# Moving two PSUM evacuations from the Scalar to the Vector engine in the steady loop, and reordering the Tensor and Scalar engine steps around them

A Trainium2 kernel in raw Bass, reviewed for correctness before it was run.

## The reference

~~~python
import numpy as np
import jax
import jax.numpy as jnp
def _softmax(x, axis=-1):
    return jax.nn.softmax(x, axis=axis)
def _gelu(x):
    return jax.nn.gelu(x, approximate=True)
def _silu(x):
    return jax.nn.silu(x)
def _sigmoid(x):
    return jax.nn.sigmoid(x)
def _layernorm(x, axis=-1, eps=1e-05):
    m = jnp.mean(x, axis=axis, keepdims=True)
    v = jnp.var(x, axis=axis, keepdims=True)
    return (x - m) / jnp.sqrt(v + eps)
def _scatter_add(tgt, idx, src, axis=0):
    return tgt.at[idx].add(src)
def _segment_sum(src, seg, n):
    return jax.ops.segment_sum(src, seg, n)
kernel_name = 'mk_lm_tower_d1_tok_ids256_r4_a9478b'
def setup_inputs(seed: int=0):
    np.random.seed(seed)
    _w = jnp.asarray
    def _rec_inputs():
        import jax
        import jax.numpy as jnp
        _rk = jax.random.key(seed)
        x = jax.random.randint(jax.random.fold_in(_rk, 1), (128, 128), 0, 100001, jnp.int32)
        return x
    x = _rec_inputs()
    def _L0_tok_setup():
        import jax, jax.numpy as jnp
        import numpy as np
        NUM_ITEMS = 25000
        D = 64
        FOURIER_DIM = 64
        VISIT_DIM = 24
        RESIDUAL_SCALE = 0.1
        LN_EPS = 1e-05
        def _layer_norm(x, gamma, beta):
            mu = jnp.mean(x, axis=-1, keepdims=True)
            var = jnp.mean(jnp.square(x - mu), axis=-1, keepdims=True)
            return (x - mu) * jax.lax.rsqrt(var + LN_EPS) * gamma + beta
        key = jax.random.key(seed)
        ks = jax.random.split(key, 12)
        item_ids = jax.random.randint(ks[0], (128, 512), 0, NUM_ITEMS + 1)
        emb_table = 0.02 * jax.random.normal(ks[1], (NUM_ITEMS + 1, D), dtype=jnp.float32)
        emb_table = emb_table.at[0].set(0.0)
        geo_table = jax.random.normal(ks[2], (NUM_ITEMS + 1, FOURIER_DIM), dtype=jnp.float32)
        visit_table = jax.random.uniform(ks[3], (NUM_ITEMS + 1, VISIT_DIM), dtype=jnp.float32)
        def xavier(k, fan_in, fan_out):
            lim = np.sqrt(6.0 / (fan_in + fan_out))
            return jax.random.uniform(k, (fan_in, fan_out), jnp.float32, -lim, lim)
        w_item = xavier(ks[4], D, D)
        b_item = jnp.zeros((D,), jnp.float32)
        w_geo = xavier(ks[5], FOURIER_DIM, D)
        b_geo = jnp.zeros((D,), jnp.float32)
        w_visit = xavier(ks[6], VISIT_DIM, D)
        b_visit = jnp.zeros((D,), jnp.float32)
        w_fuse = xavier(ks[7], 3 * D, D)
        b_fuse = jnp.zeros((D,), jnp.float32)
        ln_gamma = jnp.ones((D,), jnp.float32)
        ln_beta = jnp.zeros((D,), jnp.float32)
        return dict(item_ids=item_ids, emb_table=emb_table, geo_table=geo_table, visit_table=visit_table, w_item=w_item, b_item=b_item, w_geo=w_geo, b_geo=b_geo, w_visit=w_visit, b_visit=b_visit, w_fuse=w_fuse, b_fuse=b_fuse, ln_gamma=ln_gamma, ln_beta=ln_beta)
    _L0_tok_all = _L0_tok_setup()
    _L0_tok_in = {k: v for k, v in _L0_tok_all.items() if k in ('emb_table', 'geo_table', 'visit_table', 'w_item', 'b_item', 'w_geo', 'b_geo', 'w_visit', 'b_visit', 'w_fuse', 'b_fuse', 'ln_gamma', 'ln_beta')}
    del _L0_tok_all
    def _L0_attn_setup():
        import jax, jax.numpy as jnp
        import numpy as np
        DIM = 64
        HEADS = 4
        HEAD_DIM = DIM // HEADS
        SCALE = HEAD_DIM ** (-0.5)
        key = jax.random.key(seed)
        ks = jax.random.split(key, 9)
        B, N, C = (2, 1024, DIM)
        x = jax.random.normal(ks[0], (B, N, C), dtype=jnp.float32)
        lim = np.sqrt(6.0 / (C + C)).astype(np.float32)
        def w(k):
            return jax.random.uniform(k, (C, C), dtype=jnp.float32, minval=-lim, maxval=lim)
        return {'x': x, 'Wq': w(ks[1]), 'bq': jnp.zeros((C,), jnp.float32), 'Wk': w(ks[2]), 'bk': jnp.zeros((C,), jnp.float32), 'Wv': w(ks[3]), 'bv': jnp.zeros((C,), jnp.float32), 'Wo': w(ks[4]), 'bo': jnp.zeros((C,), jnp.float32)}
    _L0_attn_all = _L0_attn_setup()
    _L0_attn_in = {k: v for k, v in _L0_attn_all.items() if k in ('Wq', 'bq', 'Wk', 'bk', 'Wv', 'bv', 'Wo', 'bo')}
    del _L0_attn_all
    def _L0_ffn_setup():
        import jax, jax.numpy as jnp
        import numpy as np
        B, S, D = (8, 1024, 64)
        H = 4 * D
        CAPACITY = 0.5
        key = jax.random.key(seed)
        ks = jax.random.split(key, 6)
        x = jax.random.normal(ks[0], (B, S, D), dtype=jnp.float32)
        attention_mask = jnp.zeros((B, 1, 1, S), dtype=jnp.float32)
        wr = jax.random.normal(ks[1], (D, 1), dtype=jnp.float32) * 0.02
        br = jnp.zeros((1,), dtype=jnp.float32)
        w1 = jax.random.normal(ks[2], (D, H), dtype=jnp.float32) * 0.02
        b1 = jnp.zeros((H,), dtype=jnp.float32)
        w2 = jax.random.normal(ks[3], (H, D), dtype=jnp.float32) * 0.02
        b2 = jnp.zeros((D,), dtype=jnp.float32)
        return {'x': x, 'attention_mask': attention_mask, 'wr': wr, 'br': br, 'w1': w1, 'b1': b1, 'w2': w2, 'b2': b2}
    _L0_ffn_all = _L0_ffn_setup()
    _L0_ffn_in = {k: v for k, v in _L0_ffn_all.items() if k in ('attention_mask', 'wr', 'br', 'w1', 'b1', 'w2', 'b2')}
    del _L0_ffn_all
    return {'x': x, 'L0_tok_emb_table': _L0_tok_in['emb_table'], 'L0_tok_geo_table': _L0_tok_in['geo_table'], 'L0_tok_visit_table': _L0_tok_in['visit_table'], 'L0_tok_w_item': _L0_tok_in['w_item'], 'L0_tok_b_item': _L0_tok_in['b_item'], 'L0_tok_w_geo': _L0_tok_in['w_geo'], 'L0_tok_b_geo': _L0_tok_in['b_geo'], 'L0_tok_w_visit': _L0_tok_in['w_visit'], 'L0_tok_b_visit': _L0_tok_in['b_visit'], 'L0_tok_w_fuse': _L0_tok_in['w_fuse'], 'L0_tok_b_fuse': _L0_tok_in['b_fuse'], 'L0_tok_ln_gamma': _L0_tok_in['ln_gamma'], 'L0_tok_ln_beta': _L0_tok_in['ln_beta'], 'L0_attn_Wq': _L0_attn_in['Wq'], 'L0_attn_bq': _L0_attn_in['bq'], 'L0_attn_Wk': _L0_attn_in['Wk'], 'L0_attn_bk': _L0_attn_in['bk'], 'L0_attn_Wv': _L0_attn_in['Wv'], 'L0_attn_bv': _L0_attn_in['bv'], 'L0_attn_Wo': _L0_attn_in['Wo'], 'L0_attn_bo': _L0_attn_in['bo'], 'L0_ffn_attention_mask': _L0_ffn_in['attention_mask'], 'L0_ffn_wr': _L0_ffn_in['wr'], 'L0_ffn_br': _L0_ffn_in['br'], 'L0_ffn_w1': _L0_ffn_in['w1'], 'L0_ffn_b1': _L0_ffn_in['b1'], 'L0_ffn_w2': _L0_ffn_in['w2'], 'L0_ffn_b2': _L0_ffn_in['b2']}
def reference(x, L0_tok_emb_table, L0_tok_geo_table, L0_tok_visit_table, L0_tok_w_item, L0_tok_b_item, L0_tok_w_geo, L0_tok_b_geo, L0_tok_w_visit, L0_tok_b_visit, L0_tok_w_fuse, L0_tok_b_fuse, L0_tok_ln_gamma, L0_tok_ln_beta, L0_attn_Wq, L0_attn_bq, L0_attn_Wk, L0_attn_bk, L0_attn_Wv, L0_attn_bv, L0_attn_Wo, L0_attn_bo, L0_ffn_attention_mask, L0_ffn_wr, L0_ffn_br, L0_ffn_w1, L0_ffn_b1, L0_ffn_w2, L0_ffn_b2):
    import jax
    import jax.numpy as jnp
    def _L0_tok_ref(item_ids, emb_table, geo_table, visit_table, w_item, b_item, w_geo, b_geo, w_visit, b_visit, w_fuse, b_fuse, ln_gamma, ln_beta):
        import jax, jax.numpy as jnp
        import numpy as np
        NUM_ITEMS = 25000
        D = 64
        FOURIER_DIM = 64
        VISIT_DIM = 24
        RESIDUAL_SCALE = 0.1
        LN_EPS = 1e-05
        def _layer_norm(x, gamma, beta):
            mu = jnp.mean(x, axis=-1, keepdims=True)
            var = jnp.mean(jnp.square(x - mu), axis=-1, keepdims=True)
            return (x - mu) * jax.lax.rsqrt(var + LN_EPS) * gamma + beta
        gelu = lambda x: jax.nn.gelu(x, approximate=False)
        safe_ids = jnp.clip(item_ids, 0, emb_table.shape[0] - 1)
        item_emb = emb_table[safe_ids]
        fourier_feat = geo_table[safe_ids]
        visit_feat = visit_table[safe_ids]
        item_h = gelu(item_emb @ w_item + b_item)
        geo_h = gelu(fourier_feat @ w_geo + b_geo)
        visit_h = gelu(visit_feat @ w_visit + b_visit)
        cat = jnp.concatenate([item_h, geo_h, visit_h], axis=-1)
        fused = _layer_norm(gelu(cat @ w_fuse + b_fuse), ln_gamma, ln_beta)
        valid_mask = (item_ids != 0)[..., None].astype(fused.dtype)
        fused = fused * valid_mask
        return item_emb + RESIDUAL_SCALE * fused
    def _L0_attn_ref(x, Wq, bq, Wk, bk, Wv, bv, Wo, bo):
        import jax, jax.numpy as jnp
        import numpy as np
        DIM = 64
        HEADS = 4
        HEAD_DIM = DIM // HEADS
        SCALE = HEAD_DIM ** (-0.5)
        B, N, C = x.shape
        x = jnp.clip(x, -10000.0, 10000.0)
        def heads(t):
            return t.reshape(B, N, HEADS, HEAD_DIM).transpose(0, 2, 1, 3)
        q = heads((x @ Wq.T + bq).astype(jnp.float32))
        k = heads((x @ Wk.T + bk).astype(jnp.float32))
        v = heads((x @ Wv.T + bv).astype(jnp.float32))
        attn = jnp.einsum('bhnd,bhmd->bhnm', q, k) * SCALE
        attn = jax.nn.softmax(attn, axis=-1)
        out = jnp.einsum('bhnm,bhmd->bhnd', attn, v)
        out = out.transpose(0, 2, 1, 3).reshape(B, N, C)
        out = out.astype(jnp.bfloat16).astype(jnp.float32)
        return out @ Wo.T + bo
    def _L0_ffn_ref(x, attention_mask, wr, br, w1, b1, w2, b2):
        import jax, jax.numpy as jnp
        import numpy as np
        B, S, D = (8, 1024, 64)
        H = 4 * D
        CAPACITY = 0.5
        b, s, d = x.shape
        weights = (jnp.einsum('bsd,do->bso', x, wr) + br)[..., 0]
        k = max(1, int(CAPACITY * s))
        kk = k - 1 if k > 1 else 1
        _, idx = jax.lax.top_k(weights, k)
        sel_idx = idx[:, :kk]
        sel = jnp.take_along_axis(x, sel_idx[:, :, None], axis=1)
        h = jax.nn.gelu(jnp.einsum('bkd,dh->bkh', sel, w1) + b1)
        y = jnp.einsum('bkh,hd->bkd', h, w2) + b2
        w_sel = jnp.take_along_axis(weights, sel_idx, axis=1)
        y = y * w_sel[..., None]
        batch_idx = jnp.arange(b)[:, None]
        processed = jnp.zeros_like(x).at[batch_idx, sel_idx].set(y)
        return processed + x
    h = _L0_tok_ref(x, L0_tok_emb_table, L0_tok_geo_table, L0_tok_visit_table, L0_tok_w_item, L0_tok_b_item, L0_tok_w_geo, L0_tok_b_geo, L0_tok_w_visit, L0_tok_b_visit, L0_tok_w_fuse, L0_tok_b_fuse, L0_tok_ln_gamma, L0_tok_ln_beta)
    h = h + _L0_attn_ref(_layernorm(h, axis=-1), L0_attn_Wq, L0_attn_bq, L0_attn_Wk, L0_attn_bk, L0_attn_Wv, L0_attn_bv, L0_attn_Wo, L0_attn_bo)
    h = h + _L0_ffn_ref(_layernorm(h, axis=-1), L0_ffn_attention_mask, L0_ffn_wr, L0_ffn_br, L0_ffn_w1, L0_ffn_b1, L0_ffn_w2, L0_ffn_b2)
    return h
_drawn_inputs = setup_inputs
def setup_inputs(seed=0):
    import zlib
    import numpy as np
    out = dict(_drawn_inputs(seed))
    spreads = {'L0_tok_b_item': (0.0, 0.1),
     'L0_tok_b_geo': (0.0, 0.1),
     'L0_tok_b_visit': (0.0, 0.1),
     'L0_tok_b_fuse': (0.0, 0.1),
     'L0_tok_ln_gamma': (1.0, 0.2),
     'L0_tok_ln_beta': (0.0, 0.1),
     'L0_attn_bq': (0.0, 0.652),
     'L0_attn_bk': (0.0, 0.8),
     'L0_attn_bv': (0.0, 0.1),
     'L0_attn_bo': (0.0, 0.1),
     'L0_ffn_b1': (0.0, 0.8),
     'L0_ffn_b2': (0.0, 0.8)}
    factors = {'L0_tok_w_item': 2.709, 'L0_ffn_wr': 8.0, 'L0_ffn_w1': 8.0, 'L0_ffn_w2': 8.0}
    for name, (base, spread) in spreads.items():
        noise = np.random.default_rng([zlib.crc32(name.encode()), seed]).standard_normal(out[name].shape)
        drawn = base * np.exp(spread * noise) if base else spread * noise
        out[name] = jnp.asarray(drawn.astype(out[name].dtype))
    for name, factor in factors.items():
        out[name] = (out[name] * factor).astype(out[name].dtype)
    return out
~~~

## The kernel before

This version passed the check below.

Parts that the change does not touch are left out, as marked.

~~~python
from contextlib import ExitStack
import concourse.bass as bass
from concourse import mybir
F32 = mybir.dt.float32
F32R = mybir.dt.float32r
BF16 = mybir.dt.bfloat16
I32 = mybir.dt.int32
ALU = mybir.AluOpType
ACT = mybir.ActivationFunctionType
AX = mybir.AxisListType.X
P = 128
D = 64
VD = 24
FEAT = 2 * D + VD
HEADS = 4
HD = D // HEADS
VC = 32
HID = 4 * D
GB = 4
NG = P // GB
GT = GB * P
ROW = P // HEADS
KEEP = P // 2 - 1
LN_EPS = 1e-5
SCALE = HD ** -0.5
LOWEST = -3.0e38
FIRST = 4
TAIL = P - GB * 4
PARTS = ((0, TAIL), (TAIL, P))
DVE_SUMS = ((0, 16), (16, 8), (24, 8), (32, 8), (40, 8), (48, 8), (TAIL, 8), (P - GB, GB))
POOL_SUMS = ((56, 8), (64, 8), (72, 8), (80, 8), (88, 8), (96, 8), (104, 8), (TAIL + 8, 4))
ACT_SCALES = (1, 2, 3)
STORES = "PPPDDPPPPDDDDPDD"
_COLS = [
# ... lines 35 to 44 left out
PACKED = _at
def build(nc, ids, table, turned, packed, out):
    with ExitStack() as ctx:
        def sb(name, shape, dt=F32):
            return ctx.enter_context(nc.sbuf_tensor(name, shape, dt))
        def sem(name):
            return ctx.enter_context(nc.semaphore(name))
# ... lines 52 to 63 left out
        R = sb("R", [P, P, D])
        Y = sb("Y", [P, P, D])
        W = sb("W", [P, P])
        idx = [sb(f"idx{p}", [P, GB], I32) for p in range(2)]
        G = [sb(f"G{p}", [P, GB + 1, FEAT]) for p in range(2)]
# ... lines 69 to 90 left out
        V = [sb(f"V{p}", [P, GB, HEADS, VC]) for p in range(2)]
        neg_max = sb("neg_max", [P, P])
        max_t = sb("max_t", [GB * HEADS, P])
        prob = sb("prob", [P, GB, HEADS, P])
        pv_t = sb("pv_t", [P, GT])
        rsum = sb("rsum", [P, GB, HEADS])
        o = sb("o", [P, GB, P], BF16)
        o_t = sb("o_t", [P, GT], BF16)
        c3 = sb("c3", [P, GB, D])
        x3 = sb("x3", [P, GB, D])
        x3t = sb("x3t", [P, 2 * P])
        xw = sb("xw", [P, GB, D])
        hid = sb("hid", [P, 2, GT])
# ... lines 104 to 113 left out
        psum = ctx.enter_context(nc.psum_tensor("psum", [P, 8, 512], F32))
# ... lines 115 to 121 left out
        S = {n: sem(n) for n in (
            "idx_ready", "gv_ready", "gt_ready", "vt_ready", "gt_out", "vt_out", "ig_ready",
            "vi_ready",
            "cat_ready", "catv_ready", "fu_ready", "fused_ready", "ft_ready",
            "st1_ready", "mv1_ready", "ve1_ready", "rs1_ready", "rm1_ready", "c1_ready", "t1_ready", "s1_ready", "c2_ready", "c3_ready",
            "u0_ready", "u_ready", "h1_ready", "st2_ready", "mv2_ready",
            "ve2_ready", "rs2_ready", "x2_ready",
            "xt_ready", "x2t_ready", "q_ready", "k_ready", "v_ready",
            "qs_ready", "ks_ready", "v_out",
            "s_ready", "max_ready", "mt_ready", "max_t_ready", "max_row_in", "st_ready",
            "prob_ready", "pv_ready", "pvt_out", "pb_ready", "rsum_ready", "o_ready", "ot_ready", "o_t_ready", "wo_ready",
            "h2_ready", "st3_ready", "mv3_ready", "ve3_ready", "rs3_ready", "x3_ready",
            "xw_ready", "w_ready", "r_ready", "x3t_ready", "x3t_out", "f1_ready",
            "hid_ready", "f2_ready", "y_ready",
        )}
# ... lines 137 to 143 left out
        def wait(eng, name, per, g, k=None, alone=False):
# ... lines 145 to 151 left out
            if alone and type(g) is not int:
                eng.sem_inc(passed, 1)
        def ends(eng, name, per, g, k=None, alone=False):
            if type(g) is int:
                wait(eng, name, per, g, k, alone)
# ... lines 157 to 171 left out
        def filling(i):
            return type(i) is int and i < 0
        def ffn_bank(d):
            return 1 if late(d + 1) else 6
        Q_BANKS, K_BANKS = (3, 4), (1, 2)
# ... lines 177 to 195 left out
        def _(sp):
# ... lines 197 to 199 left out
            def step(i, odd, half):
                c = i
                if on(c):
                    wait(sp, "max_t_ready", 1, c)
                    sp.dma_start(q_s[odd][HD:P:ROW, :].rearrange("h (b q) -> h b q", b=GB),
                                 max_t[:, :]).then_inc(S["max_row_in"], 16)
            pipeline(sp, step)
            step(NG - 2, 0, NG // 2 - 1)
# ... lines 208 to 223 left out
        def _(pool):
# ... lines 225 to 238 left out
            def base(g, par):
# ... lines 240 to 245 left out
                pool.tensor_tensor(in_pairs(u), in_pairs(u0), items(G[par][:, :, :]), ALU.add
                                   ).then_inc(S["u_ready"], 1)
            def visit(g, par, g_half):
                pool.wait_ge(gathered[par], g_half * 64 + 64)
                wait(pool, "vt_ready", 1, g - 1, alone=True)
# ... lines 251 to 261 left out
            last.then_inc(zeros_ready, 1)
            visit(0, 0, 0)
            pool.wait_ge(consts_ready, 1)
            base(0, 0)
# ... lines 266 to 284 left out
            def step(i, odd, half):
# ... lines 286 to 292 left out
                if on(nxt):
                    visit(nxt, 1 - odd, half + 1 + odd)
                if on(d):
                    weighted(d)
# ... lines 297 to 328 left out
        def _(act):
# ... lines 330 to 339 left out
            def exponentials(c, h):
                ends(act, "pv_ready", 1, c - 1)
                wait(act, "st_ready", HEADS, c, h + 1)
                act.activation(prob[:, :, h, :], bank[h].rearrange("p (b q) -> p b q", b=GB),
                               ACT.Exp, scale=SCALE).then_inc(S["prob_ready"], 1)
            def hidden(d, m):
                ends(act, "f2_ready", 1, d - 1)
                wait(act, "f1_ready", 4, d)
                act.activation(by_row(hid[:, m, :]), two_banks((ffn_bank(d), ffn_bank(d) + 1), m),
                               ACT.Gelu_apprx_tanh, bias=w["b_1"][:, m:m + 1]
                               ).then_inc(S["hid_ready"], 1)
            def gathered_out(a):
                wait(act, "gt_ready", 1, a)
                act.activation(ig_in[:, :], bank[4][:, :], ACT.Copy).then_inc(S["gt_out"], 1)
            def visits_out(a):
                wait(act, "vt_ready", 1, a)
                act.activation(vi_in[0:GB * VD, :], bank[5][0:GB * VD, 0:P], ACT.Copy
                               ).then_inc(S["vt_out"], 1)
            def item_geo(a):
                wait(act, "ig_ready", 1, a)
                act.activation(by_row(cat[:, :]), two_banks((6, 7)), ACT.Gelu, bias=w["b_ig"]
                               ).then_inc(S["cat_ready"], 1)
            def visit(a):
                wait(act, "vi_ready", 1, a)
                act.activation(catv[:, :], bank[4][:, 0:2 * P], ACT.Gelu, bias=w["b_vi"]
                               ).then_inc(S["catv_ready"], 1)
            def values_out(e):
                wait(act, "pv_ready", 1, e)
                act.activation(pv_t[:, :], bank[5][:, :], ACT.Copy
                               ).then_inc(S["pvt_out"], 1)
            def x2_out(b):
                wait(act, "xt_ready", 1, b)
                ends(act, "v_ready", 1, b - 1)
                act.activation(x2t[:, :], bank[4][:, 0:2 * P], ACT.Copy).then_inc(S["x2t_ready"], 1)
            def fuse(a):
                wait(act, "fu_ready", 1, a)
                ends(act, "ft_ready", 1, a - 1)
                act.activation(fused[:, :], bank[6][:, 0:2 * P], ACT.Gelu, bias=w["b_fu"]
                               ).then_inc(S["fused_ready"], 1)
            def maxima_out(c):
                wait(act, "mt_ready", 1, c)
                ends(act, "max_row_in", 16, c - 1)
                act.activation(max_t[:, :], bank[0][0:GB * HEADS, 0:P], ACT.Copy
                               ).then_inc(S["max_t_ready"], 1)
            def x3_out(d):
                wait(act, "x3t_ready", 1, d)
                act.activation(x3t[:, :], bank[ffn_bank(d) + 1][:, 0:2 * P], ACT.Copy
                               ).then_inc(S["x3t_out"], 1)
            def load_for_ffn():
                act.activation(table_for[0:1, 0:1], ident[0:1, 0:1], ACT.Gelu_apprx_tanh)
            def queries_out(b, odd):
                wait(act, "q_ready", 2, b)
                ends(act, "st_ready", HEADS, b - 2)
                act.activation(by_row(q_s[1 - odd][:, :]), two_banks(Q_BANKS),
                               ACT.Identity, bias=w["b_q"]).then_inc(S["qs_ready"], 1)
            def load_for_exp():
                act.activation(table_for[0:1, 1:2], ident[0:1, 0:1], ACT.Exp)
            def step(i, odd, half):
                a, b, c, e, d = i + 2, i + 1, i, i - 1, i - 2
                if on(e):
                    exponentials(e, 2)
                if on(e):
                    exponentials(e, 3)
                if on(e):
                    exponentials(e, 0)
                if on(e):
                    exponentials(e, 1)
                if on(a):
                    gathered_out(a)
                if on(a):
                    visits_out(a)
                if on(a):
                    item_geo(a)
                if on(a):
                    visit(a)
                if on(e):
                    values_out(e)
                if on(b):
                    x2_out(b)
                if on(a):
                    fuse(a)
                if on(c):
                    maxima_out(c)
                if on(d):
                    x3_out(d)
                if on(d):
                    load_for_ffn()
                if on(b):
                    queries_out(b, odd)
                if on(d):
                    hidden(d, 0)
                if on(d):
                    hidden(d, 1)
            pipeline(act, step)
            exponentials(NG - 3, 2)
            exponentials(NG - 3, 3)
            exponentials(NG - 3, 0)
            exponentials(NG - 3, 1)
            values_out(NG - 3)
            x2_out(NG - 1)
            maxima_out(NG - 2)
            x3_out(NG - 4)
            load_for_ffn()
            queries_out(NG - 1, 0)
            hidden(NG - 4, 0)
            hidden(NG - 4, 1)
            exponentials(NG - 2, 2)
            exponentials(NG - 2, 3)
            exponentials(NG - 2, 0)
            exponentials(NG - 2, 1)
            x3_out(NG - 3)
            values_out(NG - 2)
            load_for_ffn()
            maxima_out(NG - 1)
            hidden(NG - 3, 0)
            hidden(NG - 3, 1)
            load_for_exp()
            exponentials(NG - 1, 0)
            exponentials(NG - 1, 1)
            exponentials(NG - 1, 2)
            exponentials(NG - 1, 3)
            values_out(NG - 1)
            x3_out(NG - 2)
            load_for_ffn()
            hidden(NG - 2, 0)
            hidden(NG - 2, 1)
            scale_routed(1)
            x3_out(NG - 1)
            scale_routed(2)
            hidden(NG - 1, 0)
            hidden(NG - 1, 1)
            scale_routed(3)
        @block.vector
        def _(dve):
            dve.wait_ge(ids_in, 16)
            dve.tensor_scalar(idx_all[:, :], ids_sb[:, :], 0, 25000, ALU.max, ALU.min
                              ).then_inc(ids_ready, 1)
# ... lines 477 to 565 left out
                part = slice(first, first + count)
                if n in ACT_SCALES:
                    dve.wait_ge(act_scaled, ACT_SCALES.index(n) + 1)
                else:
                    dve.tensor_tensor(Y[:, part, :], Y[:, part, :],
                                      coef[:, part].unsqueeze(2).to_broadcast([P, count, D]),
                                      ALU.mult).then_inc(scaled, 1)
                    dve.wait_ge(scaled, n + 1 - sum(m < n for m in ACT_SCALES))
                dve.tensor_tensor(R[:, part, :], R[:, part, :], Y[:, part, :], ALU.add
                                  ).then_inc(summed, 1)
            def ffn_out(d):
                wait(dve, "f2_ready", 1, d)
                dve.tensor_tensor(
                    of(Y, d), bank[ffn_bank(d) + 1][:, 0:GB * D].rearrange("p (b d) -> p b d", b=GB),
                    w["b2"].unsqueeze(1).to_broadcast([P, GB, D]), ALU.add
                ).then_inc(S["y_ready"], 1)
            def residual(d):
                wait(dve, "wo_ready", 1, d)
                dve.tensor_tensor(of(R, d), of(R, d),
                                  wo_bank(d)[:, 0:GB * D].rearrange("p (b d) -> p b d", b=GB),
                                  ALU.add).then_inc(S["h2_ready"], 1)
            def maxima(c, heads):
                for h in heads:
                    wait(dve, "s_ready", HEADS, c, h + 1)
                    dve.tensor_reduce(neg_max[:, GB * h:GB * h + GB],
                                      bank[h].rearrange("p (b k) -> p b k", b=GB),
                                      AX, ALU.max, negate=True).then_inc(S["max_ready"], 1)
            pv = bank[5][:, :].rearrange("p (b h d) -> p b h d", b=GB, h=HEADS)
            def next_indices(n, odd):
                dve.tensor_copy(idx[1 - odd][:, :], of(idx_all, n)
                                ).then_inc(S["idx_ready"], 1)
            def norm2(b):
                wait(dve, "rs2_ready", 1, b)
                ends(dve, "xt_ready", 1, b - 1)
                wait(dve, "c2_ready", 1, b)
                scale(x2, c2, rs2, "x2_ready")
            def norm3(d):
                wait(dve, "rs3_ready", 1, d)
                ends(dve, "r_ready", 1, d - 1)
                ends(dve, "x3t_ready", 1, d - 1)
                wait(dve, "c3_ready", 1, d)
                scale(x3, c3, rs3, "x3_ready")
            def sums(e):
                wait(dve, "pb_ready", 1, e)
                dve.reciprocal(rsum[:, :, :], pv[:, :, :, HD]).then_inc(S["rsum_ready"], 1)
            def divide(e):
                wait(dve, "rsum_ready", 1, e)
                ends(dve, "ot_ready", 1, e - 1)
                dve.tensor_tensor(
                    o[:, :, 0:D].rearrange("p b (h d) -> p b h d", h=HEADS), pv[:, :, :, 0:HD],
                    rsum[:, :, :].unsqueeze(3).to_broadcast([P, GB, HEADS, HD]), ALU.mult
                ).then_inc(S["o_ready"], 1)
            def keys_out(b, odd):
                wait(dve, "k_ready", 2, b)
                ends(dve, "st_ready", HEADS, b - 2)
                dve.tensor_scalar(by_row(k_s[1 - odd][:, :]), two_banks(K_BANKS), w["b_k"],
                                  None, ALU.add).then_inc(S["ks_ready"], 1)
            def attention_out(e):
                wait(dve, "ot_ready", 1, e)
                dve.tensor_copy(o_t[:, :], bank[0][:, 0:2 * P].bitcast(BF16)
                                ).then_inc(S["o_t_ready"], 1)
            def with_gamma(a):
                wait(dve, "c1_ready", 1, a)
                dve.tensor_tensor(t1[:, :, :], c1[:, :, :],
                                  g_tenth[:, :].unsqueeze(1).to_broadcast([P, GB, D]), ALU.mult
                                  ).then_inc(S["t1_ready"], 1)
            def v_out(b, odd):
                wait(dve, "v_ready", 1, b)
                ends(dve, "pv_ready", 1, b - 2)
                dve.tensor_tensor(
                    V[1 - odd][:, :, :, 0:HD],
                    bank[4][:, 0:GB * D].rearrange("p (b h d) -> p b h d", b=GB, h=HEADS),
                    w["bv"].rearrange("p (h d) -> p h d", h=HEADS).unsqueeze(1).to_broadcast(
                        [P, GB, HEADS, HD]), ALU.add).then_inc(S["v_out"], 1)
            def masked(a):
                wait(dve, "t1_ready", 1, a, alone=True)
                ends(dve, "u_ready", 1, a)
                wait(dve, "rs1_ready", 1, a, alone=True)
                dve.tensor_tensor(rm1[:, :], rs1[:, :], of(valid, a), ALU.mult
                                  ).then_inc(S["rm1_ready"], 1)
            def norm1(a):
                wait(dve, "rm1_ready", 1, a, alone=True)
                scale(s1, t1, rm1, "s1_ready")
            def rows(a):
                wait(dve, "s1_ready", 1, a)
                dve.tensor_tensor(of(R, a), s1[:, :, :], u[:, :, :], ALU.add
                                  ).then_inc(S["h1_ready"], 1)
            def sums3(e):
                wait(dve, "h2_ready", 1, e, alone=True)
                stats(kept(e), st3, "st3_ready", e)
            def route(d):
                wait(dve, "xw_ready", 1, d)
                dve.tensor_reduce(of(W, d), xw[:, :, :], AX, ALU.add
                                  ).then_inc(S["w_ready"], 1)
            def step(i, odd, half):
                a, b, c, e, d = i + 2, i + 1, i, i - 1, i - 2
                if on(i + 3):
                    next_indices(i + 3, odd)
                if on(d):
                    center(c3, of(R, d), mv3, "c3_ready", d)
                if on(b):
                    norm2(b)
                if on(d):
                    norm3(d)
                if on(c):
                    maxima(c, (1,))
                if on(e):
                    sums(e)
                if on(e):
                    divide(e)
                if on(b):
                    keys_out(b, odd)
                if on(e):
                    attention_out(e)
                if on(a):
                    wait(dve, "ft_ready", 1, a, alone=True)
                    stats(lambda s: ft[:, s, :], st1, "st1_ready", a)
                if on(a):
                    means(st1, mv1, "st1_ready", "mv1_ready", a)
                if on(a):
                    variances(mv1, ve1, "mv1_ready", "ve1_ready", a)
                if on(a):
                    center(c1, ft, mv1, "c1_ready", a)
                if on(a):
                    with_gamma(a)
                if on(b):
                    v_out(b, odd)
                if on(a):
                    masked(a)
                if on(a):
                    norm1(a)
                if on(e):
                    residual(e)
                if on(a):
                    rows(a)
                if on(e):
                    sums3(e)
                if on(a):
                    wait(dve, "h1_ready", 1, a, alone=True)
                    stats(kept(a), st2, "st2_ready", a)
                if on(e):
                    means(st3, mv3, "st3_ready", "mv3_ready", e)
                if on(a):
                    means(st2, mv2, "st2_ready", "mv2_ready", a)
                if on(d):
                    ffn_out(d)
                if on(a):
                    variances(mv2, ve2, "mv2_ready", "ve2_ready", a)
                if on(e):
                    variances(mv3, ve3, "mv3_ready", "ve3_ready", e)
                if on(b):
                    maxima(b, (0,))
                if on(b):
                    maxima(b, (2,))
                if on(a):
                    center(c2, of(R, a), mv2, "c2_ready", a)
                if on(b):
                    maxima(b, (3,))
                if on(d):
                    route(d)
            pipeline(dve, step, ahead=3)
            take_weights(0)
            center(c3, of(R, NG - 4), mv3, "c3_ready", NG - 4)
# ... lines 729 to 790 left out
        def _(pe):
# ... lines 792 to 799 left out
            def attention_t(e):
                wait(pe, "o_ready", 1, e)
                wait(pe, "max_t_ready", 1, e + 1)
                for s in range(GB):
                    last = mm(bank[0][:, s * D:(s + 1) * D].bitcast(BF16),
# ... lines 805 to 807 left out
            def project(e):
                wait(pe, "o_t_ready", 1, e)
                if late(e + 1):
                    ends(pe, "prob_ready", GB, e)
                else:
                    wait(pe, "hid_ready", 2, e - 1)
# ... lines 814 to 819 left out
            def ffn_second(d):
                wait(pe, "hid_ready", 2, d)
                for s in range(GB):
                    for m in range(2):
                        last = mm(bank[ffn_bank(d) + 1][:, s * D:(s + 1) * D],
                                  hid[:, m, slot(s)[0]], w["w_2"][:, m * D:(m + 1) * D],
                                  start=(m == 0), stop=(m == 1))
# ... lines 827 to 838 left out
            def values(odd):
                for s in range(GB):
                    for h in range(HEADS):
                        last = mm(bank[5][h * VC:(h + 1) * VC, s * P:(s + 1) * P],
                                  V[1 - odd][:, s, h, :], prob[:, slot(s)[1], h, :],
                                  start=True, stop=True, tile_position=(0, h * VC))
                last.then_inc(S["pv_ready"], 1)
            def values_back(e):
                wait(pe, "pvt_out", 1, e)
                for s in range(GB):
                    last = mm(bank[5][:, s * P:(s + 1) * P], pv_t[:, s * P:(s + 1) * P], ident,
                              start=True, stop=True, is_transpose=True)
                last.then_inc(S["pb_ready"], 1)
            def scores_t(odd, at):
                tok = slice(at * P, (at + 1) * P)
                for h in range(HEADS):
                    rows = slice(ROW * h, ROW * h + ROW)
                    last = mm(bank[h][:, tok], k_s[odd][rows, tok], q_s[odd][rows, tok],
                              start=True, stop=True, tile_position=(ROW * h, 0))
                    if at == GB - 1:
                        last.then_inc(S["st_ready"], 1)
            def gathered_t(a, odd, half):
                pe.wait_ge(gathered[odd], (half + 1) * 64 + 64)
                wait(pe, "v_out", 1, a - 2)
                for s in range(GB):
                    last = mm(bank[4][:, s * P:(s + 1) * P], G[odd][:, s, 0:2 * D], ident,
                              start=True, stop=True, is_transpose=True)
                last.then_inc(S["gt_ready"], 1)
            def visits_t(a):
                wait(pe, "gv_ready", 1, a)
                wait(pe, "c1_ready", 1, a - 1)
                mm(bank[5][0:GB * VD, 0:P], gv[:, :, :].rearrange("p b d -> p (b d)"), ident,
                   start=True, stop=True, is_transpose=True).then_inc(S["vt_ready"], 1)
            def scores(c, odd):
                wait(pe, "ks_ready", 1, c)
                wait(pe, "qs_ready", 1, c)
                wait(pe, "prob_ready", HEADS, c - 1)
                for at in range(GB):
                    tok = slice(at * P, (at + 1) * P)
                    for h in range(HEADS):
                        rows = slice(ROW * h, ROW * h + ROW)
                        last = mm(bank[h][:, tok], q_s[odd][rows, tok], k_s[odd][rows, tok],
                                  start=True, stop=True, tile_position=(ROW * h, 0))
                        if at == GB - 1:
                            last.then_inc(S["s_ready"], 1)
            def item_geo(a):
                wait(pe, "gt_out", 1, a, alone=True)
                wait(pe, "h2_ready", 1, a - 4, alone=True)
                wait(pe, "y_ready", 1, a - 5, alone=True)
                for n in range(2):
                    for r in range(2):
                        rows = slice(r * D, r * D + D)
                        m = (n + r) % 2
                        last = mm(bank[6 + n][m * D:(m + 1) * D, 0:2 * P], w["w_ig"][rows, m * D:(m + 1) * D],
                                  ig_in[rows, n * 2 * P:(n + 1) * 2 * P], start=True, stop=True,
                                  tile_position=(r * D, m * D))
                last.then_inc(S["ig_ready"], 1)
            def visit(a):
                wait(pe, "vt_out", 1, a)
                for n in range(2):
                    last = mm(bank[4][:, n * P:(n + 1) * P],
                              w["w_vi"][0:GB * VD, n * P:(n + 1) * P], vi_in[0:GB * VD, :],
                              start=True, stop=True)
                last.then_inc(S["vi_ready"], 1)
            def values_of(e, odd):
                ends(pe, "prob_ready", GB, e)
                ends(pe, "v_out", 1, e)
                wait(pe, "vt_out", 1, e + 3)
                values(odd)
            def fuse(a):
                wait(pe, "cat_ready", 1, a)
                wait(pe, "catv_ready", 1, a)
                mm(bank[6][:, 0:2 * P], w["w_fv"], catv[:, :], start=True, stop=False)
                for n in range(2):
                    last = mm(bank[6][n * D:(n + 1) * D, 0:2 * P], w["w_f"],
                              cat[:, :].rearrange("p (r s q) -> p s r q", r=2, s=2)[:, n],
                              start=False, stop=True, tile_position=(0, n * D))
                last.then_inc(S["fu_ready"], 1)
            def x2_t(b):
                wait(pe, "x2_ready", 1, b)
                ends(pe, "catv_ready", 1, b + 1)
                for j in range(2):
                    last = mm(bank[4][:, j * P:(j + 1) * P],
                              x2[:, 2 * j:2 * j + 2, :].rearrange("p r d -> p (r d)"),
                              ident, start=True, stop=True, is_transpose=True)
                last.then_inc(S["xt_ready"], 1)
            def x3_t(d):
                wait(pe, "x3_ready", 1, d)
                ends(pe, "cat_ready", 1, d + 4)
                for j in range(2):
                    last = mm(bank[ffn_bank(d) + 1][:, j * P:(j + 1) * P],
                              x3[:, 2 * j:2 * j + 2, :].rearrange("p r d -> p (r d)"),
                              ident, start=True, stop=True, is_transpose=True)
                last.then_inc(S["x3t_ready"], 1)
            def maxima_t(c):
                wait(pe, "max_ready", GB, c)
                mm(bank[0][:, 0:P], neg_max[:, :], ident, start=True, stop=True,
                   is_transpose=True).then_inc(S["mt_ready"], 1)
            def queries(b):
                wait(pe, "x2t_ready", 1, b)
                ends(pe, "max_ready", GB, b - 1)
                for r in range(2):
                    rows = slice(r * D, r * D + D)
                    mm(bank[Q_BANKS[r]][:, 0:2 * P], w["w_q"][rows, :], x2t[rows, :],
                       start=True, stop=True, tile_position=(r * D, 0)
                       ).then_inc(S["q_ready"], 1)
            def keys(b):
                ends(pe, "max_ready", GB, b - 1)
                for r in range(2):
                    rows = slice(r * D, r * D + D)
                    mm(bank[K_BANKS[r]][:, 0:2 * P], w["w_k"][rows, :], x2t[rows, :],
                       start=True, stop=True, tile_position=(r * D, 0)
                       ).then_inc(S["k_ready"], 1)
            def fused_t(a):
                wait(pe, "fused_ready", 1, a)
                wait(pe, "o_ready", 1, a - 3)
                for n in range(2):
                    last = mm(bank[5][:, n * P:(n + 1) * P], fused[:, n * P:(n + 1) * P],
                              ident, start=True, stop=True, is_transpose=True)
                last.then_inc(S["ft_ready"], 1)
            def ffn_first(d):
                wait(pe, "x3t_out", 1, d)
                ends(pe, "fused_ready", 1, d + 4)
                for m in range(2):
                    for r in range(2):
                        rows = slice(r * D, r * D + D)
                        mm(bank[ffn_bank(d) + r][:, m * 2 * P:(m + 1) * 2 * P],
                           w["w_1"][rows, m * P:(m + 1) * P], x3t[rows, :],
                           start=True, stop=True, tile_position=(r * D, 0)
                           ).then_inc(S["f1_ready"], 1)
            def scores_back(c, odd):
                wait(pe, "max_row_in", 16, c)
                wait(pe, "o_t_ready", 1, c - 1)
                wait(pe, "qs_ready", 1, c + 1)
                wait(pe, "ks_ready", 1, c + 1)
                for at in range(GB):
                    scores_t(odd, at)
            def v_product(b):
                wait(pe, "qs_ready", 1, b)
                for j in range(2):
                    last = mm(bank[4][:, j * P:(j + 1) * P], x2t[:, j * P:(j + 1) * P],
                              w["w_v"], start=True, stop=True)
                last.then_inc(S["v_ready"], 1)
            def step(i, odd, half):
                a, b, c, e, d = i + 2, i + 1, i, i - 1, i - 2
                if on(a):
                    gathered_t(a, odd, half)
                if on(a):
                    visits_t(a)
                if filling(i):
                    keep_busy(2 * P)
                if on(c):
                    scores(c, odd)
                if on(a):
                    item_geo(a)
                if on(a):
                    visit(a)
                if filling(i):
                    keep_busy(2 * P)
                if on(e):
                    values_of(e, odd)
                if on(a):
                    fuse(a)
                if filling(i):
                    keep_busy(2 * P)
                if on(b):
                    x2_t(b)
                if on(e):
                    values_back(e)
                if on(d):
                    x3_t(d)
                if on(c):
                    maxima_t(c)
                if on(b):
                    queries(b)
                if on(b):
                    keys(b)
                if on(e):
                    attention_t(e)
                if on(a):
                    fused_t(a)
                if filling(i):
                    keep_busy(2 * P)
                if on(d):
                    ffn_first(d)
                if on(c):
                    scores_back(c, odd)
                if on(b):
                    v_product(b)
                if on(e):
                    project(e)
                if on(d):
                    ffn_second(d)
            pipeline(pe, step)
            scores(NG - 2, 0)
            weights_t(0)
            values_of(NG - 3, 0)
            x2_t(NG - 1)
            values_back(NG - 3)
            x3_t(NG - 4)
            maxima_t(NG - 2)
            queries(NG - 1)
            keys(NG - 1)
            attention_t(NG - 3)
            ffn_first(NG - 4)
            scores_back(NG - 2, 0)
            v_product(NG - 1)
            project(NG - 3)
            ffn_second(NG - 4)
            scores(NG - 1, 1)
            x3_t(NG - 3)
            values_of(NG - 2, 1)
            ffn_first(NG - 3)
            values_back(NG - 2)
            maxima_t(NG - 1)
            attention_t(NG - 2)
            project(NG - 2)
            scores_back(NG - 1, 1)
            ffn_second(NG - 3)
            coefficients(0)
            values_of(NG - 1, 0)
            x3_t(NG - 2)
            values_back(NG - 1)
            ffn_first(NG - 2)
            attention_t(NG - 1)
            project(NG - 1)
            ffn_second(NG - 2)
            x3_t(NG - 1)
            weights_t(1)
            ffn_first(NG - 1)
            ffn_second(NG - 1)
            coefficients(1)
def kernel(x, L0_tok_emb_table, L0_tok_geo_table, L0_tok_visit_table, L0_tok_w_item,
           L0_tok_b_item, L0_tok_w_geo, L0_tok_b_geo, L0_tok_w_visit, L0_tok_b_visit,
           L0_tok_w_fuse, L0_tok_b_fuse, L0_tok_ln_gamma, L0_tok_ln_beta, L0_attn_Wq, L0_attn_bq,
           L0_attn_Wk, L0_attn_bk, L0_attn_Wv, L0_attn_bv, L0_attn_Wo, L0_attn_bo,
           L0_ffn_attention_mask, L0_ffn_wr, L0_ffn_br, L0_ffn_w1, L0_ffn_b1, L0_ffn_w2,
           L0_ffn_b2):
    import numpy as np
    import concourse.bacc as bacc
    from concourse.bass_utils import run_bass_kernel_spmd
    c = {n: np.zeros((P, b - a), np.float32) for n, (a, b) in COL.items()}
    def per_head(wt):
        wide = np.zeros((wt.shape[0], HEADS, ROW), np.float32)
        wide[:, :, :HD] = wt.reshape(wt.shape[0], HEADS, HD)
        return wide.reshape(wt.shape[0], P)
    for n, src in (("w_q", L0_attn_Wq), ("w_k", L0_attn_Wk)):
# ... lines 1086 to 1118 left out
    args = [nc.dram_tensor(n, a.shape, mybir.dt.from_np(a.dtype), kind="ExternalInput").ap()
            for n, a in arrays.items()]
    out = nc.dram_tensor("out", (P, P, D), F32, kind="ExternalOutput").ap()
# ... lines 1122 to 1125 left out
~~~

## The change

The change relieves the Scalar engine in the software-pipelined loop. The copies of the transposed row maxima and of the transposed third-norm activations now run on the Vector engine. On the Tensor engine the visit projection goes ahead of the item/geo projection, the first FFN product ahead of the attention transpose, and the value product ahead of the transposed scores, so that consumers start sooner. Two waits are added in the new order, and the hand-written tail keeps its old assignment of work.

~~~diff
--- before.py
+++ after.py
@@ -408,21 +408,17 @@
                     gathered_out(a)
                 if on(a):
                     visits_out(a)
                 if on(a):
+                    visit(a)
+                if on(a):
                     item_geo(a)
-                if on(a):
-                    visit(a)
                 if on(e):
                     values_out(e)
                 if on(b):
                     x2_out(b)
                 if on(a):
                     fuse(a)
-                if on(c):
-                    maxima_out(c)
-                if on(d):
-                    x3_out(d)
                 if on(d):
                     load_for_ffn()
                 if on(b):
                     queries_out(b, odd)
@@ -614,8 +610,17 @@
                 dve.tensor_tensor(
                     o[:, :, 0:D].rearrange("p b (h d) -> p b h d", h=HEADS), pv[:, :, :, 0:HD],
                     rsum[:, :, :].unsqueeze(3).to_broadcast([P, GB, HEADS, HD]), ALU.mult
                 ).then_inc(S["o_ready"], 1)
+            def maxima_out(c):
+                wait(dve, "mt_ready", 1, c)
+                ends(dve, "max_row_in", 16, c - 1)
+                dve.tensor_copy(max_t[:, :], bank[0][0:GB * HEADS, 0:P]
+                                ).then_inc(S["max_t_ready"], 1)
+            def x3_out(d):
+                wait(dve, "x3t_ready", 1, d)
+                dve.tensor_copy(x3t[:, :], bank[ffn_bank(d) + 1][:, 0:2 * P]
+                                ).then_inc(S["x3t_out"], 1)
             def keys_out(b, odd):
                 wait(dve, "k_ready", 2, b)
                 ends(dve, "st_ready", HEADS, b - 2)
                 dve.tensor_scalar(by_row(k_s[1 - odd][:, :]), two_banks(K_BANKS), w["b_k"],
@@ -672,8 +677,12 @@
                 if on(e):
                     sums(e)
                 if on(e):
                     divide(e)
+                if on(d):
+                    x3_out(d)
+                if on(c):
+                    maxima_out(c)
                 if on(b):
                     keys_out(b, odd)
                 if on(e):
                     attention_out(e)
@@ -893,8 +902,9 @@
                                   ig_in[rows, n * 2 * P:(n + 1) * 2 * P], start=True, stop=True,
                                   tile_position=(r * D, m * D))
                 last.then_inc(S["ig_ready"], 1)
             def visit(a):
+                wait(pe, "gt_out", 1, a)
                 wait(pe, "vt_out", 1, a)
                 for n in range(2):
                     last = mm(bank[4][:, n * P:(n + 1) * P],
                               w["w_vi"][0:GB * VD, n * P:(n + 1) * P], vi_in[0:GB * VD, :],
@@ -957,9 +967,9 @@
                               ident, start=True, stop=True, is_transpose=True)
                 last.then_inc(S["ft_ready"], 1)
             def ffn_first(d):
                 wait(pe, "x3t_out", 1, d)
-                ends(pe, "fused_ready", 1, d + 4)
+                wait(pe, "fused_ready", 1, d + 4)
                 for m in range(2):
                     for r in range(2):
                         rows = slice(r * D, r * D + D)
                         mm(bank[ffn_bank(d) + r][:, m * 2 * P:(m + 1) * 2 * P],
@@ -989,13 +999,13 @@
                     keep_busy(2 * P)
                 if on(c):
                     scores(c, odd)
                 if on(a):
-                    item_geo(a)
-                if on(a):
                     visit(a)
                 if filling(i):
                     keep_busy(2 * P)
+                if on(a):
+                    item_geo(a)
                 if on(e):
                     values_of(e, odd)
                 if on(a):
                     fuse(a)
@@ -1012,20 +1022,20 @@
                 if on(b):
                     queries(b)
                 if on(b):
                     keys(b)
+                if on(d):
+                    ffn_first(d)
                 if on(e):
                     attention_t(e)
                 if on(a):
                     fused_t(a)
                 if filling(i):
                     keep_busy(2 * P)
-                if on(d):
-                    ffn_first(d)
+                if on(b):
+                    v_product(b)
                 if on(c):
                     scores_back(c, odd)
-                if on(b):
-                    v_product(b)
                 if on(e):
                     project(e)
                 if on(d):
                     ffn_second(d)
~~~

## The check

The check is the build for the chip, then a run in the instruction-level simulator with its race detector on. The run must end, and the outputs must be finite and agree with the reference within bounds. The ways it can end:

A. it passes
B. a data race: two accesses to the same memory (SBUF, PSUM or DRAM) that nothing orders, a PSUM bank conflict among them
C. a semaphore race: a wait that different increments can meet, or an increment or clear that is not ordered with a wait and can change what the wait sees
D. deadlock or hang: instructions wait on each other for ever, whether the build finds the cycle, the simulator stops, or the run times out
E. NaN or inf turns up in an output or on the way
F. wrong values: finite, but they differ from the reference by more than the check allows
G. a read of memory that was never written or still holds another tile's data, or an access out of bounds
H. the build refuses the kernel: no space, an operand or instruction that the hardware rules do not allow, or a check of the builder such as low-precision accumulation
I. the chip stops the program with an error

## The review, before the run

Notation for trip i: a=i+2, b=i+1, c=i, e=i-1, d=i-2. `ends` emits a wait only for integer groups, so inside the loop every `ends` must follow from other waits.

**PSUM banks, new PE order**
- Bank 4: `gathered_t(a)` is read by ACT `gathered_out`. `visit(a)` now comes before `item_geo(a)`, whose wait used to cover this, and it gains `wait(pe, "gt_out", 1, a)`. `x2_t(b)` follows `fuse(a)`, which waits on `catv_ready`. `queries(b)` waits on `x2t_ready`, and `v_product(b)` keeps its own `qs_ready` wait for b, so moving it before `scores_back` is safe. The next `gathered_t` waits on `v_out`.
- Banks 6 and 7: `fuse(a)` leaves bank 6 for ACT to read. `ffn_first(d)` used to follow `fused_t(a)`, which waits on `fused_ready`. It now precedes it, and the `ends` became `wait(pe, "fused_ready", 1, d + 4)`, with d+4=a. Bank 7 is covered by `x3t_out`. `project(e)` waits for both halves of `hid_ready` for e-1=d, and `ffn_second` waits the same way. The next `item_geo` waits on `h2_ready` and `y_ready`.
- Bank 0: DVE `maxima_out(c)` reads it after `mt_ready`. `attention_t(e)` waits on `max_t_ready` for e+1=c. `scores_back` waits on `o_t_ready` and `max_row_in`.
- Bank 5: `values_of` waits on `vt_out` for e+3=a. `fused_t` waits on `o_ready`.
- The Trainium skill's PSUM page says two engines on one bank and quadrant collide even on two reads. DVE `x3_out` reads bank 7 while ACT `fuse` may read bank 6, which are different banks. ACT `item_geo`, which reads both, ended before `x3_t` because `fuse` waited on `cat_ready`.

**SBUF reuse without the loop's `ends`**
- `max_t`: the DMA of c-1 must finish reading. `mt_ready(c)` comes from PE after `scores_back(c-1)`, which waited on `max_row_in`. Covered.
- `x3t`: `x3t_ready(d)` follows `ffn_first(d-1)` in PE order, and the Trainium skill's TensorE page has matmuls finishing in program order. Covered.
- ACT lost two waits. Its skipped `ends` still follow from other waits: `hid` from `f1_ready`, `fused` from `fu_ready`, `x2t` from `xt_ready`, `q_s` from `q_ready`, `prob` from `st_ready`.
- `cat`, `catv`, `ig_in` and `vi_in` are rewritten only after a PE signal that follows their last reader.

**Semaphores with two producers**
`max_t_ready` and `x3t_out` are raised by DVE in the pipeline and by ACT in the tail. This place deserves the least trust.
- The pipeline ends at i=29. DVE raises `max_t_ready` 30 times (c=0..29), and ACT adds c=30 and 31.
- ACT's first raise needs `mt_ready(30)`, which follows PE `attention_t(28)`, which waited for DVE's 30th raise.
- For `x3t_out`, DVE covers d=0..27 and ACT d=28..31. ACT's first raise needs `x3t_ready(28)`, after `ffn_first(27)` waited on DVE's 28th.
- Both hand-overs are ordered and the totals stay 32. The buffers' write-after-write order follows the same chains.

**Deadlock**
- DVE runs `norm2`, `norm3`, `maxima` head 1, `sums`, `divide`, `x3_out`, `maxima_out`, `keys_out`, `attention_out`.
- `x3_t` and `maxima_t` precede `ffn_first` on PE and need only DVE work ahead of `sums`, plus ACT `values_out`.
- `ffn_first` needs `x3_out` and ACT `fuse`. `attention_t` then needs `divide` and `maxima_out`. ACT `queries_out` needs only `queries`, so `v_product` proceeds. No edge points backwards.
- ACT's `visit`, `item_geo` order matches PE's.
- In the tail, `ffn_first(28)` names group 32. The old `ends` called the same `wait` for an integer, so that behaviour is unchanged.

**Filling**
The body of `keep_busy` is not shown. Its old four positions leave bank 0 as the plausible free bank, and moving `item_geo` past one of them does not touch bank 0.

**Types and numerics**
Both new copies are fp32 with one PSUM input and matching shapes: [16, 128] and [128, 256]. `k_s`, another matmul operand, already comes from DVE. Copy results are unchanged. ACT's tail still finds its own definitions.

Chances: A 0.90, B 0.03, C 0.02, D 0.02, E 0.003, F 0.01, G 0.005, H 0.01, I 0.002.

Forecast: A

## The result

The version passed the check.

## An earlier try

An earlier version of this change failed with a data race:

~~~text
PsumBankConflict: PSUM bank conflict (core 0): PE WRITE(psum) and the earlier Activation READ(psum) both use PSUM bank 6, partitions 0-31, and nothing orders them: the earlier instruction is Activation instruction #73 and engine PE is only synchronized with Activation instructions through #72. Two engines may not access one 2048-byte PSUM bank within the same 32-partition quadrant at the same time, reads included and whether or not their bytes overlap (here partitions 0-127 on Activation and 0-127 on PE): the bank is one single-ported RAM per partition and the hardware does not arbitrate. On trn2 the NEFF runs to completion and NRT reports TRAINIUM_NC_ERROR_TYPE_PSUM_COLLISION (NRT_EXEC_COMPLETED_WITH_ERR, code 1004), a colliding read can return corrupted data and a colliding Activation or DVE write is mostly dropped; measured for every pairing of a PE write, an Activation read or write and a DVE read or write in one block, clean across quadrants and across banks. Order the two with a semaphore wait, or put them on different banks. (neuron-cc's scheduler fences such pairs, in a pass concourse does not run; Tile serializes the accesses to each PSUM bank.)
[cut]
~~~

From that version to this one:

~~~diff
--- before.py
+++ after.py
@@ -962,19 +962,19 @@
             def fused_t(a):
                 wait(pe, "fused_ready", 1, a)
                 wait(pe, "o_ready", 1, a - 3)
                 for n in range(2):
                     last = mm(bank[5][:, n * P:(n + 1) * P], fused[:, n * P:(n + 1) * P],
                               ident, start=True, stop=True, is_transpose=True)
                 last.then_inc(S["ft_ready"], 1)
             def ffn_first(d):
                 wait(pe, "x3t_out", 1, d)
-                ends(pe, "fused_ready", 1, d + 4)
+                wait(pe, "fused_ready", 1, d + 4)
                 for m in range(2):
                     for r in range(2):
                         rows = slice(r * D, r * D + D)
                         mm(bank[ffn_bank(d) + r][:, m * 2 * P:(m + 1) * 2 * P],
                            w["w_1"][rows, m * P:(m + 1) * P], x3t[rows, :],
                            start=True, stop=True, tile_position=(r * D, 0)
                            ).then_inc(S["f1_ready"], 1)
             def scores_back(c, odd):
                 wait(pe, "max_row_in", 16, c)
~~~

## Which parts matter

Each of these was run through the same check:

- the change without its part at lines 676 to 897 (from `if on(b):`) of the kernel before: deadlocked ("DeadlockException: Deadlock detected! / simulate(): machine quiescent with 20 timeline(s) still parked — deadlock: /   core 0 I-1120: parked on SemWait { wait: SyncWait { sync_type: semaphore, id: 146, ant_name: Some("s_ready"), wait_mode: sem_ge_imm, wait_value: Some(5), wait_reg: None }, receive_overhead_ns: 7 }")
- the change without its part at lines 961 to 961 (from `ends(pe, "fused_ready", 1, d + 4)`) of the kernel before: failed with a data race ("PsumBankConflict: PSUM bank conflict (core 0): PE WRITE(psum) and the earlier Activation READ(psum) both use PSUM bank 6, partitions 0-31, and nothing orders them: the earlier instruction is Activation instruction #73 and engine PE is only synchronized with Activation instructions through #72. Two engines may not access one 2048-byte PSUM bank within the same 32-partition quadrant at the same time, reads included and whether or not their bytes overlap (here partitions 0-127 on Activation and 0-127 on PE): the bank is one single-ported RAM per partition a")

## Why

The riskiest place is PSUM bank 6, and the runs decide it. In the new Tensor order, `fuse(a)` writes `bank[6][:, 0:2 * P]` and `ffn_first(d)` later writes `bank[ffn_bank(d) + r]`, which is bank 6 for `r = 0` outside the late groups. The Scalar engine reads bank 6 between the two, in its own `fuse(a)`. Since d+4 equals a in every step, `wait(pe, "fused_ready", 1, d + 4)` names exactly that read.

The kernel before had at least two orders here. `fused_t(a)`, with its wait on `fused_ready`, preceded `ffn_first(d)`. In addition, `x3t_out` came from the Scalar engine, where `x3_out` followed `fuse`. The change removes both: `ffn_first` moves up, and `x3_out` moves to the Vector engine. The line that remained, `ends(pe, "fused_ready", 1, d + 4)`, calls `wait` only under `if type(g) is int:`.

The earlier try and the run with this part left out kept `ends`. Both failed with a conflict between "PE WRITE(psum) and the earlier Activation READ(psum)" on bank 6. The message puts the unordered Scalar instruction one past the last that PE had synchronized with. That fits the code: `queries(b)` waits on `x2t_ready` from `x2_out(b)`, and `fuse(a)` comes next in the Scalar step.

The second risk is that the moved copies have two homes. In the step, only the Vector engine now raises `max_t_ready` and `x3t_out`; in the tail, the Scalar engine does. The tail starts at `maxima_out(NG - 2)` and `x3_out(NG - 4)`, so the counts are 30 + 2 and 28 + 4, both 32. The hand-over is ordered: `attention_t(28)` waits for `max_t_ready` of group 29 before the Tensor engine reaches `maxima_t(30)`. Likewise `ffn_first(27)` waits for `x3t_out` before `x3_t(28)`.

The run without the part at lines 676 to 897 lost the Vector calls, while the Scalar calls stayed removed. In code order, the Tensor engine reaches `scores_back(0)` at i = 0, before `scores(1)` at i = 1. It waits there for `max_row_in`, whose transfer waits for `max_t_ready`, which nothing raises before the tail. On the Vector engine, `maxima(b, (0,))` at i = 0 needs `scores(1)`. The reported wait for `s_ready` at 5 fits 4·1 + 1.

The third risk is the order inside the Vector step. The calls follow `divide(e)` and precede `attention_out(e)`. On the Tensor engine, `ffn_first(d)` now precedes `attention_t(e)`. Had `x3_out(d)` been put after `attention_out(e)`, the Tensor engine would stop at `ffn_first` waiting for `x3t_out`. The Vector engine would stop earlier in its step, waiting for `ot_ready` from the `attention_t` behind it (not run).

Bank 0 holds because `maxima_out(c)` reads it after `mt_ready`. The next write, `attention_t(e)`, waits on `max_t_ready` for e+1; at i = 0, where no group e exists yet, `scores_back` waits on `max_row_in`. Moving `v_product(b)` ahead of `scores_back(c)` is safe because it keeps its own wait on `qs_ready`.

The evidence does not settle whether `wait(pe, "gt_out", 1, a)` in `visit` is needed. It was removed only together with the Vector calls, in a run that deadlocked. The Scalar engine issues `gathered_out` before `visits_out`, so `vt_out` may already imply it (not run). Most of `wait` and the bodies of `pipeline` and `keep_busy` are left out, so the handling of group 32 in `ffn_first(28)` is seen only through the passes of this version and of the kernel before.

## On a chip

The pass shows ordering and values in the simulator, not that the moved copies make the kernel faster; no chip run or timing is shown. The Trainium skill's PSUM page says that two engines on one bank and quadrant at the same time end the run with status 1004 and can corrupt reads, so on a chip the `fused_ready` wait matters in the same way.

## The review in hindsight

The forecast was right. The deciding step was reading `ends` as "emits a wait only for integer groups" and requiring another cover for each one in the loop. It then noted that `ffn_first(d)` "now precedes" `fused_t(a)`, "and the `ends` became" a `wait` on group a. The earlier try and the left-out run confirm that this line carries the order on bank 6.

One point was thinner than it could have been. The review named `fused_t` as the old cover for bank 6, but not another one: `x3t_out` used to be raised by the Scalar engine after its `fuse`. Moving `x3_out` to the Vector engine took that away as well. This did not affect the conclusion.

The two-producer count, 30 + 2 and 28 + 4, and the hand-over through `attention_t(28)` and `ffn_first(27)` were worked out with numbers and stand. The remark that bank 0 is the plausible bank for `keep_busy` is a guess about code left out, and was marked as such.

## What to carry to other kernels

When an operation moves to another engine, list what its completion signal used to imply about the earlier instructions of the old engine; those implications may go away with it. When a step moves ahead of a neighbour on the same engine, look for waits that the neighbour made on its behalf, and check that a helper such as `ends` really emits a wait inside the loop. For PSUM, make this check per bank and quadrant, reads included. Also check that every removed call is made again somewhere, since a signal nobody raises can stop engines far from the missing line.
